# A change to a kernel

A Trainium2 kernel in raw Bass. Each change is traced through the code before it is run; then its result is given, and at the end why.

## The inputs

From the reference program:

~~~python
kernel_name = 'mk_lm_tower_d2_tok_ids256_r4_27cbf0'
~~~

The reference program's inputs, by name, type and shape:

~~~text
x: int32 [64, 256]
L0_tok_emb_2: float32 [125000, 64]
L0_tok_emb_3: float32 [125000, 64]
L0_tok_emb_4: float32 [125000, 64]
L0_attn_gamma: float32 [64]
L0_attn_beta: float32 [64]
L0_attn_Wq: float32 [64, 256]
L0_attn_Wk: float32 [64, 256]
L0_attn_Wv: float32 [64, 256]
L0_attn_Wg: float32 [64, 256]
L0_attn_bg: float32 [256]
L0_attn_Wo: float32 [256, 64]
L0_attn_bo: float32 [64]
L0_ffn_ln1_w: float32 [64]
L0_ffn_ln2_w: float32 [64]
L0_ffn_wq: float32 [64, 64]
L0_ffn_wk: float32 [32, 64]
L0_ffn_wv: float32 [32, 64]
L0_ffn_wo: float32 [64, 64]
L0_ffn_router_w: float32 [8, 64]
L0_ffn_w1: float32 [8, 170, 64]
L0_ffn_w2: float32 [8, 64, 170]
L0_ffn_w3: float32 [8, 170, 64]
L1_attn_W_in: float32 [64, 256]
L1_attn_conv_k: float32 [4, 128]
L1_attn_conv_b: float32 [128]
L1_attn_W_x: float32 [128, 144]
L1_attn_W_dt: float32 [16, 128]
L1_attn_b_dt: float32 [128]
L1_attn_A_log: float32 [128, 64]
L1_attn_D_param: float32 [128]
L1_attn_W_out: float32 [128, 64]
L1_ffn_Wr: float32 [64, 64]
L1_ffn_br: float32 [64]
L1_ffn_W1: float32 [64, 64, 128]
L1_ffn_b1: float32 [64, 128]
L1_ffn_W2: float32 [64, 128, 64]
L1_ffn_b2: float32 [64, 64]
~~~

## The kernel

This version passes the check below. Parts that the changes do not touch are left out, as marked.

~~~python
import math
from contextlib import ExitStack
import concourse.bass as bass
from concourse import mybir
F32 = mybir.dt.float32
BF16 = mybir.dt.bfloat16
I32 = mybir.dt.int32
U32 = mybir.dt.uint32
ALU = mybir.AluOpType
ACT = mybir.ActivationFunctionType
AX_X = mybir.AxisListType.X
P = 128
SEQ, LEN, D = 64, 256, 64
TILES = SEQ * LEN // P
VOCAB, PRIME = 125000, 31
LN_EPS, RMS_EPS = 1e-5, 1e-6
class Kit:
# ... lines 18 to 23 left out
    def sb(self, ctx, name, shape, dt=F32):
        return ctx.enter_context(self.nc.sbuf_tensor(name, shape, dt))
    def ps(self, ctx, name, shape, dt=F32):
        return ctx.enter_context(self.nc.psum_tensor(name, shape, dt))
# ... lines 28 to 31 left out
    def block(self, ctx, last=False):
# ... lines 33 to 39 left out
            def _(sp):
                for handle in done[0::5]:
                    sp.sem_clear(handle)
            @block.gpsimd
            def _(pool):
                for handle in done[1::5]:
                    pool.sem_clear(handle)
            @block.scalar
            def _(act):
                for handle in done[2::5]:
                    act.sem_clear(handle)
            @block.vector
            def _(dve):
                for handle in done[3::5]:
                    dve.sem_clear(handle)
            @block.tensor
            def _(pe):
                for handle in done[4::5]:
                    pe.sem_clear(handle)
    def hold(self, eng, sem, value):
        eng.wait_ge(sem, value)
        eng.sem_inc(self.held, 1)
def bcast(ap, n):
    return ap.unsqueeze(2).to_broadcast([ap.shape[0], ap.shape[1], n])
def embed_and_logits(nc, kit, a, H, YT, LOGITS):
    G = 8
    STEPS = TILES // G
    with ExitStack() as c:
        sb = lambda n, s, d=F32: kit.sb(c, n, s, d)
# ... lines 69 to 74 left out
        rows = sb("rows", [P, 3, TILES], U32)
# ... lines 76 to 83 left out
        ident = sb("ident1", [P, P])
# ... lines 85 to 92 left out
        tok_in, w_in, rows_ready, cleared = sem("tok_in"), sem("w_in"), sem("rows_ready"), sem("cleared")
# ... lines 94 to 97 left out
        block = kit.block(c)
        @block.sync
        def _(sp):
            sp.wait_ge(zero_ready, 1)
            sp.dma_start(tok_i[0:64, 4:260], a["x"]).then_inc(tok_in, 16)
            sp.dma_start(tok_i[64:128, 3:259], a["x"]).then_inc(tok_in, 16)
            sp.dma_start(ident[:], a["ident"]).then_inc(w_in, 16)
            sp.dma_start(wqk[:], a["attn_wqk"]).then_inc(w_in, 16)
            sp.dma_start(gb[:], a["attn_gb"]).then_inc(w_in, 16)
# ... lines 107 to 236 left out
def row_softmax(nc, kit, a, LOGITS, MIX):
    scale = 1.0 / (32 ** 0.5) / (LEN ** 0.5)
    with ExitStack() as c:
        sb = lambda n, s, d=F32: kit.sb(c, n, s, d)
        sem = lambda n: kit.sem(c, n)
        ident = sb("ident2", [P, P])
# ... lines 243 to 246 left out
        w_in, lmax, expd, twice_ready, t_done = sem("w_in2"), sem("lmax"), sem("expd"), sem("twice_ready"), sem("t_done2")
        block = kit.block(c)
        @block.sync
        def _(sp):
            sp.dma_start(ident[:], a["ident"]).then_inc(w_in, 16)
# ... lines 252 to 270 left out
        def _(act):
            act.wait_ge(lmax, 1)
            act.activation(prob[:], prob[:], ACT.Exp, scale=scale).then_inc(expd, 1)
        @block.tensor
        def _(pe):
            pe.wait_ge(w_in, 16)
            pe.wait_ge(twice_ready, 1)
            for p in range(4):
                tr = pe.transpose(ps_t[:, p, :], twice[:, p, :, :].rearrange("p k s -> p (k s)"), ident[:])
            tr.then_inc(t_done, 1)
def row_attention_out(nc, kit, a, H, YT, MIX, h1):
    N = TILES // 2
    with ExitStack() as c:
        sb = lambda n, s, d=F32: kit.sb(c, n, s, d)
        sem = lambda n: kit.sem(c, n)
        ident = sb("ident3", [P, P])
# ... lines 287 to 300 left out
        w_in, yt_ready, vg_done, v_out, gz_out, sig = (sem(n) for n in ("w_in3", "yt_ready3", "vg_done", "v_out", "gz_out", "sig"))
        o_done, og_out, t_done, ogt_out, h_done, h_out, stored = (sem(n) for n in ("o_done", "og_out", "t_done3", "ogt_out", "h_done", "h_out", "stored3"))
        block = kit.block(c)
        @block.sync
        def _(sp):
            for dst, src in ((ident[:], a["ident"]), (wvg[:], a["attn_wvg"]), (wo[:], a["attn_wo"]),
                             (bg[:], a["attn_bg"].to_broadcast([P, 256])), (bo[:], a["attn_bo"].to_broadcast([P, D]))):
                sp.dma_start(dst, src).then_inc(w_in, 16)
            with sp.Fori(0, N // 2) as i:
                kit.hold(sp, h_out, i * 2 + 2)
                for l2 in range(2):
                    sp.dma_start(h1.rearrange("s (lp l2) d -> l2 s lp d", l2=2)[l2][:, bass.ds(i * 4, 4), :],
                                 H[64 * l2:64 * l2 + 64, bass.ds(i * 4, 4), :]).then_inc(stored, 16)
            sp.wait_ge(stored, 16 * N)
        @block.gpsimd
        def _(pool):
            with pool.Fori(0, N // 2) as i:
                for b in range(2):
                    kit.hold(pool, vg_done, i * 2 + b + 1)
                    pool.tensor_copy(yt[:, b, :], YT[:, bass.ds(i * 2 + b, 1), :].rearrange("p a t -> p (a t)")).then_inc(yt_ready, 1)
        @block.scalar
        def _(act):
# ... lines 323 to 328 left out
            def turned(i, b):
                kit.hold(act, t_done, i * 2 + b + 1)
                act.activation(ogt[:, b].rearrange("p l k t -> p (l k t)"), ps_t[:].rearrange("p l k t -> p (l k t)"), ACT.Copy).then_inc(ogt_out, 1)
# ... lines 332 to 345 left out
        def _(dve):
# ... lines 347 to 351 left out
            def gated(i, b):
# ... lines 353 to 373 left out
        def _(pe):
# ... lines 375 to 394 left out
            def out_rows(i, b):
                kit.hold(pe, ogt_out, i * 2 + b + 1)
                for l in range(2):
                    for k in range(2):
                        mm = pe.matmul(ps_h[:, 2 * b + l, :], ogt[:, b, l, k, :], wo[:, k, :], start=(k == 0), stop=(k == 1))
                mm.then_inc(h_done, 1)
# ... lines 401 to 430 left out
def causal_attention(nc, kit, a, h1, H, X2):
    with ExitStack() as c:
        sb = lambda n, s, d=F32: kit.sb(c, n, s, d)
        sem = lambda n: kit.sem(c, n)
        ident = sb("ident4", [P, P])
        identb = sb("identb4", [P, P], BF16)
# ... lines 437 to 471 left out
        block = kit.block(c)
# ... lines 473 to 482 left out
        def _(sp):
            for dst, src in ((ident[:], a["ident"]), (maskf[:], a["causal"]), (wqkv[:], a["ffn_wqkv"]), (wo[:], a["ffn_wo"]),
                             (ln1[:], a["ffn_ln1"]), (rope[:], a["rope"])):
                sp.dma_start(dst, src).then_inc(s["w_in"], 16)
            with sp.Fori(0, SEQ) as n:
                kit.hold(sp, s["rows_in"], n * 16 + 16)
                sp.dma_start(H[:, bass.ds(n * 2, 2), :], h1.rearrange("s (two p) d -> p (s two) d", p=P)[:, bass.ds(n * 2, 2), :]).then_inc(s["rows_in"], 16)
            sp.wait_ge(s["rows_in"], 16 * SEQ + 16)
# ... lines 491 to 504 left out
        def _(dve):
# ... lines 506 to 511 left out
            dve.sem_inc(s["exps"], 1)
# ... lines 513 to 518 left out
            def step(b, par, tail=True, middle=True, head=True):
# ... lines 520 to 526 left out
                if head:
# ... lines 528 to 530 left out
                    dve.tensor_scalar(var[:, 1], st[:, 2], (1 + RMS_EPS) / D, RMS_EPS * LN_EPS, ALU.mult, ALU.add).then_inc(s["var_ready"], 1)
# ... lines 532 to 554 left out
        def _(act):
            act.wait_ge(s["w_in"], 96)
            act.wait_ge(s["zeroed"], 1)
            def step(b, par, tail=True, middle=True, head=True):
                n = b + 2
                if tail:
                    kit.hold(act, s["t_done"], b * 3 + 1)
                    act.activation(ET[:, 0], ps_t[:, 0], ACT.Copy).then_inc(s["t_outa"], 1)
                if middle:
                    kit.hold(act, s["v_done"], b + 2)
                    act.activation(v[:, 1 - par].rearrange("p t (h w) -> p t h w", h=4)[:, :, :, 0:16],
                                   ps_a[:, 0:2 * D].rearrange("p (t h c) -> p t h c", t=2, h=4), ACT.Copy).then_inc(s["v_out"], 1)
                if tail:
                    kit.hold(act, s["rwt_done"], b + 1)
                    act.activation(rwt[:], ps_b[0:64, LEN:2 * LEN], ACT.Copy).then_inc(s["rwt_out"], 1)
                if head:
                    kit.hold(act, s["ht_done"], n + 1)
                    act.activation(ht[:], ps_a[0:64, 0:LEN], ACT.Copy, scale=ln1[:]).then_inc(s["ht_out"], 1)
                if tail:
                    kit.hold(act, s["t_done"], b * 3 + 3)
                    act.activation(ET[:, 2], ps_t[:, 0], ACT.Copy).then_inc(s["t_outa"], 1)
                if middle:
# ... lines 577 to 583 left out
                    e.then_inc(s["exps"], 1)
            steps(act, step)
        @block.tensor
        def _(pe):
            pe.wait_ge(s["w_in"], 96)
            pe.wait_ge(s["mask_ready"], 1)
            skip = dict(skip_group_check=True)
# ... lines 591 to 614 left out
            def step(b, par, tail=True, middle=True, head=True):
# ... lines 616 to 641 left out
                if tail:
# ... lines 643 to 646 left out
                    for t, g, keys in ((0, 0, 0), (1, 1, 0), (1, 2, 1)):
                        for h in range(4):
                            mm = pe.matmul(ps_b[0:64, P * t:P * t + P], v[:, par, keys, 64 * h:64 * h + 64], ET[:, g, h, :],
                                           start=(g < 2 and h == 0), stop=(g != 1 and h == 3), **skip)
                    mm.then_inc(s["y_done"], 1)
                if head:
                    kit.hold(pe, s["q_out"], n + 1)
                    project(1)
                if tail:
                    kit.hold(pe, s["yt_out"], b + 1)
                    for t in range(2):
                        mm = pe.matmul(ps_b[:, 384 + 64 * t:448 + 64 * t], yt[:, P * t:P * t + P], wo[:], start=True, stop=True)
                    mm.then_inc(s["o_done"], 1)
            steps(pe, step)
def dense_experts(nc, kit, a, H, X2):
# ... lines 662 to 678 stand in the diff
        spreadf = sb("spreadf", [24, ROWS])
        spread = sb("spread", [24, ROWS], BF16)
        iota = sb("iota5", [P, T, NE])
        iotai = sb("iotai5", [P, T, NE], I32)
        sq = sb("sq5", [P, T, D])
# ... lines 684 to 731 stand in the diff
                x = X2[:, bass.ds(n * T, T), :]
                pool.tensor_tensor(sq[:], x, x, ALU.mult).then_inc(s["sq_ready"], 1)
            def addends(i):
# ... lines 735 to 921 stand in the diff
                for t in range(T):
                    mm = pe.transpose(ps_r[:, P * t:P * t + P], fl[:, t].rearrange("p k d -> p (k d)"), ident[:])
                mm.then_inc(s["flt_done"], 1)
# ... lines 925 to 986 stand in the diff
    PIECES = SC // 2
    TC = SC * LEN // P
    W = 2 * LEN
    CW = SC * LEN
    NS, DI, RANK = 64, 128, 16
    GROUP = 4
    with ExitStack() as c:
        sb = lambda n, s, d=F32: kit.sb(c, n, s, d)
        sem = lambda n: kit.sem(c, n)
        ident = sb("ident6", [P, P])
        w_in = sb("w_in6w", [D, 2 * DI])
        w_x = sb("w_x6", [DI, RANK + 2 * NS])
        w_dt = sb("w_dt6", [RANK, DI])
# ... lines 1000 to 1002 left out
        before = sb("before6", [NS, NS])
# ... lines 1004 to 1021 left out
        S = sb("S6", [DI, SC, LEN])
# ... lines 1023 to 1043 left out
        ps_x = [kit.ps(c, f"ps_x6{b}", [P, W]) for b in range(2)]
        ps_i = [kit.ps(c, f"ps_i6{b}", [P, W]) for b in range(2)]
        ps_g = kit.ps(c, "ps_g6", [P, W])
# ... lines 1047 to 1053 left out
        block = kit.block(c)
# ... lines 1055 to 1059 left out
        def _(sp):
            for dst, src in ((ident[:], a["ident"]), (w_in[:], a["mb_win"]), (w_x[:], a["mb_wx"]), (w_dt[:], a["mb_wdt"]),
                             (w_out[:], a["mb_wout"]), (chan[:], a["mb_chan"]), (A[:], a["mb_alog"]), (before[:], a["before"])):
                sp.dma_start(dst, src).then_inc(s["w_in"], 16)
            with sp.Fori(0, CHUNKS) as ch:
# ... lines 1065 to 1071 left out
                with sp.Fori(0, NS // GROUP ** 2) as far:
                    with sp.If(far * GROUP ** 2 < count):
                        with sp.Fori(0, GROUP) as mid:
                            with sp.If((far * GROUP + mid) * GROUP < count):
                                with sp.Fori(0, GROUP) as near:
                                    k = (far * GROUP + mid) * GROUP + near
                                    with sp.If(k < count):
                                        state = sp.value_load(todo_i[0:1, bass.ds(k, 1)], min_val=0, max_val=NS - 1)
                                        for j, dst, name in ((0, Bb, "b"), (1, Cb, "c")):
                                            kit.hold(sp, s[name + "_free"], done + k + 1)
                                            row = bc_dram[j, bass.ds(state, 1), bass.ds(ch * CW, CW)]
                                            sp.dma_start(flat(dst[:]), row.to_broadcast([DI, CW])).then_inc(s[name + "_in"], 16)
        @block.gpsimd
        def _(pool):
# ... lines 1086 to 1089 left out
            def roots(ch):
                kit.hold(pool, s["var_ready"], ch + 1)
                pool.tensor_tensor(rs[:], var[:], half[:], ALU.pow).then_inc(s["rs_ready"], 1)
# ... lines 1093 to 1109 left out
        def _(act):
# ... lines 1111 to 1113 left out
            with act.Fori(0, CHUNKS) as ch:
                def count(p):
                    return ch * PIECES + p + 1
                def two(p):
# ... lines 1118 to 1183 left out
        def _(dve):
# ... lines 1185 to 1205 left out
                dve.tensor_scalar(var[:], st[:, 2], 1.0 / D, LN_EPS, ALU.mult, ALU.add).then_inc(s["var_ready"], 1)
# ... lines 1207 to 1209 left out
            with dve.Fori(0, CHUNKS) as ch:
                for p in range(PIECES):
                    two = slice(2 * p, 2 * p + 2)
# ... lines 1213 to 1285 left out
                for p in range(PIECES):
                    two = slice(2 * p, 2 * p + 2)
                    dve.tensor_tensor(yg[:, two], Y[:, two], Gt[:, two], ALU.mult).then_inc(s["yg_ready"], 1)
                for g in range(2):
                    kit.hold(dve, s["o_done"], ch * 2 + g + 1)
                    rows = H[:, bass.ds(ch * TC + g * (TC // 2), TC // 2), :]
# ... lines 1292 to 1358 left out
    NE, HID = 64, 128
# ... lines 1360 to 1369 left out
def route_and_scatter(nc, kit, a, H, GATE, SLOT, OWNER, xs, SLOTS):
    NE, T = 64, 8
    STEPS = TILES // T
    G = 8
    Z = 2048
    with ExitStack() as c:
        sb = lambda n, s, d=F32: kit.sb(c, n, s, d)
        sem = lambda n: kit.sem(c, n)
        X = sb("X9", [P, TILES, D])
        ident = sb("ident9", [P, P])
        wr = sb("wr9", [D + 1, NE])
# ... lines 1381 to 1399 left out
        lg = sb("lg9", [P, 2, T, NE])
        top = sb("top9", [P, T, 8])
        topi = sb("topi9", [P, T, 8], U32)
        hot = sb("hot9", [P, 2, T, NE])
        both = sb("both9", [P, T, NE], BF16)
# ... lines 1405 to 1421 left out
        rows = sb("rows9", [P, 2, G, D])
        slot_now = sb("slot_now9", [P, 2, 2, G], U32)
        ps_x = kit.ps(c, "ps_x9", [P, T * P])
        ps_l = kit.ps(c, "ps_l9", [P, 512])
        ps_r = kit.ps(c, "ps_r9", [P, 512])
# ... lines 1427 to 1432 left out
        block = kit.block(c)
        @block.sync
        def _(sp):
            for dst, src in ((ident[:], a["ident"]), (wr[:], a["moe1_wr"]), (prior_f[:], a["prior"])):
                sp.dma_start(dst, src).then_inc(s["w_in"], 16)
            sp.wait_ge(s["ready"], 1)
            per = P * Z // D
            for j in range(SLOTS * P // per):
                sp.dma_start(xs[j * per:(j + 1) * per, :].rearrange("(p r) d -> p (r d)", p=P), zero[:]).then_inc(s["cleared"], 16)
# ... lines 1442 to 1473 left out
        def _(act):
            act.wait_ge(s["ready"], 1)
            def step(n, b):
                kit.hold(act, s["xt_done"], n + 1)
                for half_ in range(2):
                    cols = slice(half_ * (T * P // 2), (half_ + 1) * (T * P // 2))
# ... lines 1480 to 1508 left out
                dve.tensor_scalar(var[:], st[:, 2], 1.0 / D, LN_EPS, ALU.mult, ALU.add).then_inc(s["var_ready"], 1)
# ... lines 1510 to 1595 left out
        def _(pe):
            pe.wait_ge(s["w_in"], 48)
            pe.wait_ge(s["ready"], 2)
            skip = dict(skip_group_check=True)
# ... lines 1600 to 1610 left out
            def ranks(n, later=True):
# ... lines 1612 to 1615 left out
                for t in range(T):
                    src, to = (seen_b[:], T) if t == 0 else (both[:, t - 1], T - t)
# ... lines 1618 to 1635 left out
def run_experts(nc, kit, a, OWNER, xs, ys, SLOTS):
    NE, HID, T, BUF = 64, 128, 4, 4
    GROUPS = SLOTS // T
    with ExitStack() as c:
        sb = lambda n, s, d=F32: kit.sb(c, n, s, d)
        sem = lambda n: kit.sem(c, n)
        ident = sb("ident10", [P, P])
# ... lines 1643 to 1648 left out
        ps_x = kit.ps(c, "ps_x10", [P, 2, T * P])
# ... lines 1650 to 1655 left out
        block = kit.block(c)
# ... lines 1657 to 1669 left out
        def _(act):
            def rows(g, b):
                kit.hold(act, s["t_done"], g + BUF + 1)
                act.activation(xt[0:D, b], ps_x[0:D, b, :], ACT.Copy).then_inc(s["xt_out"], 1)
            def hidden(g, b):
                kit.hold(act, s["h_done"], g + 1)
                act.activation(h[:, b], ps_h[:, b], ACT.Relu).then_inc(s["h_out"], 1)
# ... lines 1677 to 1699 left out
        def _(dve):
# ... lines 1701 to 1707 left out
            def out_rows(g, b):
                kit.hold(dve, s["y_done"], g + BUF + 1)
                dve.tensor_copy(y[:, b], ps_y[:, b, 0:T * D].rearrange("p (t d) -> p t d", t=T)).then_inc(s["y_out"], 1)
# ... lines 1711 to 1717 left out
        def _(pe):
            pe.wait_ge(s["w_in"], 16)
            pe.wait_ge(s["ready"], 1)
            skip = dict(skip_group_check=True)
# ... lines 1722 to 1726 left out
            def hidden(g, use, b):
                kit.hold(pe, s["xt_out"], g + 1)
                kit.hold(pe, s["w_got"][b], use * (16 * T) + 16 * T)
                for t in range(T):
                    mm = pe.matmul(ps_h[:, b % 2, P * t:P * t + P], w[0:D + 1, b, t, 0:HID], xt[:, b % 2, P * t:P * t + P], start=True, stop=True)
                mm.then_inc(s["h_done"], 1)
            def down(g, b):
                kit.hold(pe, s["h_out"], g + 1)
                kit.hold(pe, s["y_out"], g + 1)
                pe.matmul(ps_y[:, b % 2, 0:T * D].rearrange("p (t d) -> p t d", t=T), bias[:], w[:, b, :, 0:D], start=True, stop=False, **skip)
                for t in range(T):
                    mm = pe.matmul(ps_y[:, b % 2, D * t:D * t + D], h[:, b % 2, P * t:P * t + P], w[:, b, t, HID:HID + D], start=False, stop=True, **skip)
                mm.then_inc(s["y_done"], 1)
# ... lines 1740 to 1756 left out
def combine(nc, kit, H, GATE, SLOT, ys, out):
    T = 8
    STEPS = TILES // T
    with ExitStack() as c:
        sb = lambda n, s, d=F32: kit.sb(c, n, s, d)
# ... lines 1762 to 1764 left out
        acc = sb("acc11", [P, 2, 2, T, D])
        picked = kit.indirect["fetched"]
        free, ready = sem("free11"), sem("ready11")
        stored = [sem("stored11_0"), sem("stored11_1")]
        block = kit.block(c, last=True)
        @block.gpsimd
        def _(pool):
            with pool.Fori(0, STEPS // 2) as i:
                for b in range(2):
                    kit.hold(pool, free, i * 2 + b + 1)
                    pool.tensor_copy(now[:, b], SLOT[:, :, bass.ds((i * 2 + b) * T, T)])
                    pool.drain()
                    for t in range(T):
                        for j in range(2):
                            pool.indirect_dma_start(got[:, b, j, t, :], None, ys,
                                                    bass.IndirectOffsetOnAxis(ap=now[:, b, j, t:t + 1], axis=0)).then_inc(picked[b], 16)
        @block.vector
        def _(dve):
            dve.sem_inc(free, 2)
            dve.sem_inc(stored[0], 16)
            dve.sem_inc(stored[1], 16)
            with dve.Fori(0, STEPS // 2) as i:
                for b in range(2):
# ... lines 1788 to 1792 left out
                    dve.tensor_tensor(acc[:, b, 1], got[:, b, 1], bcast(GATE[:, 1, here], D), ALU.mult).then_inc(free, 1)
# ... lines 1794 to 1796 left out
                    dve.tensor_tensor(acc[:, b, 0], acc[:, b, 0], H[:, here, :], ALU.add).then_inc(ready, 1)
        @block.sync
        def _(sp):
            o = out.rearrange("s (two p) d -> p (s two) d", p=P)
            with sp.Fori(0, STEPS // 2) as i:
                for b in range(2):
                    n = i * 2 + b
                    kit.hold(sp, ready, n + 1)
                    sp.dma_start(o[:, bass.ds(n * T, T), :], acc[:, b, 0]).then_inc(stored[b], 16)
            for b in range(2):
                sp.wait_ge(stored[b], 16 * (STEPS // 2 + 1))
def build(nc, a, out):
    h1 = nc.dram_tensor("h1", (SEQ, LEN, D), F32).ap()
    with ExitStack() as top:
        kit = Kit(nc, top)
        with ExitStack() as c:
            H = kit.sb(c, "H_rows", [P, TILES, D])
# ... lines 1814 to 1819 left out
        H = kit.sb(top, "H", [P, TILES, D])
# ... lines 1821 to 1827 left out
def kernel(**inputs):
# ... lines 1829 to 1833 left out
    feed = {"x": w["x"], "emb2": w["L0_tok_emb_2"], "emb3": w["L0_tok_emb_3"], "emb4": w["L0_tok_emb_4"],
# ... lines 1835 to 1841 left out
    feed["attn_gb"] = np.tile(np.stack([w["L0_attn_gamma"], w["L0_attn_beta"]], 1), (2, 1))
# ... lines 1843 to 1849 left out
    def heads(wt, kv):
        o = np.zeros((2, 64, 4, 32), f32)
        for h in range(4):
            rows = wt[(h // 2 if kv else h) * 16:][:16]
            o[0, :, h, :16] = rows.T
            o[1, :, h, :8], o[1, :, h, 8:16] = rows[8:].T, rows[:8].T
        return o.reshape(2, 64, 128)
    wq, wk = heads(w["L0_ffn_wq"], False), heads(w["L0_ffn_wk"], True)
    wv = np.repeat(w["L0_ffn_wv"].reshape(2, 16, 64), 2, axis=0).reshape(64, 64).T
    feed["ffn_wqkv"] = np.concatenate([wq[0], wq[1], wk[0], wk[1], wv], 1)
    feed["ffn_wo"] = w["L0_ffn_wo"].T
    feed["ffn_ln1"] = w["L0_ffn_ln1_w"].reshape(64, 1)
    feed["ffn_ln2"] = np.tile(w["L0_ffn_ln2_w"].reshape(64, 1), (2, 1))
    freq = 1.0 / 10000.0 ** (np.arange(0, 16, 2, dtype=f32) / 16)
    ang = np.outer(np.arange(256, dtype=f32), freq).astype(f32)
    rope = np.zeros((4, 32, 2, 256), f32)
    rope[:, :8, 0] = rope[:, 8:16, 0] = np.cos(ang).T
# ... lines 1867 to 1874 stand in the diff
    feed["moe0_wr"] = w["L0_ffn_router_w"].T
    feed["moe0_spread"] = np.tile(np.repeat(np.eye(8, dtype=f32), 170, axis=1), (3, 1))
    feed["mb_win"], feed["mb_wx"] = w["L1_attn_W_in"], w["L1_attn_W_x"]
    feed["mb_wdt"], feed["mb_wout"] = w["L1_attn_W_dt"], w["L1_attn_W_out"]
    feed["mb_chan"] = np.concatenate([w["L1_attn_conv_k"].T, np.stack([w["L1_attn_conv_b"], w["L1_attn_b_dt"], w["L1_attn_D_param"]], 1)], 1)
    feed["mb_alog"] = w["L1_attn_A_log"]
    feed["before"] = np.triu(np.ones((64, 64), f32), 1)
    feed["moe1_wr"] = np.concatenate([w["L1_ffn_Wr"], w["L1_ffn_br"][None]], 0)
    moe1 = np.zeros((64, 128, 192), f32)
    moe1[:, :64, :128], moe1[:, 64, :128] = w["L1_ffn_W1"], w["L1_ffn_b1"]
    moe1[:, 65, :64], moe1[:, :, 128:] = w["L1_ffn_b2"], w["L1_ffn_W2"]
    feed["moe1_w"] = moe1
    feed["prior"] = np.triu(np.ones((128, 128), f32), 1)
    nc = _bacc.Bacc("TRN2", target_bir_lowering=False, num_devices=1)
# ... lines 1889 to 1897 left out
~~~

## The check

Each version is built for the chip and then run in the instruction-level simulator with its race detector on. The run must end, and the outputs must be finite and agree with the reference within bounds. A version can fail by a data race, a semaphore race, a deadlock, NaN or inf, wrong values, a read of memory that it has not written, or a refusal by the build. The simulator fills memory that was never written with NaN and refuses most reads of bytes that still belong to an earlier tile.

## Change 1, to the kernel above

~~~diff
--- before.py
+++ after.py
@@ -662,17 +662,19 @@
     NE, HID = 8, 170
     ROWS = NE * HID
     CH = -(-ROWS // P)
+    LAST = CH - 1
+    PAIRS = LAST // 2
     T = 4
     BLOCKS = TILES // T
     W = T * P
+    SL = 4
     size = [min(P, ROWS - P * j) for j in range(CH)]
     with ExitStack() as c:
         sb = lambda n, s, d=F32: kit.sb(c, n, s, d)
         sem = lambda n: kit.sem(c, n)
         ident = sb("ident5", [P, P])
-        identb = sb("identb5", [P, P], BF16)
-        wide_w = sb("wide_w5", [P, ROWS])
-        w_split = sb("w_split5", [P, 2, 3, ROWS], BF16)
+        fold = sb("fold5", [P, D])
+        w13 = sb("w13_5", [P, ROWS])
         w2 = sb("w2_5", [P, CH, D])
         wr = sb("wr_5", [64, NE])
         ln2 = sb("ln2", [P, 1])
@@ -684,48 +686,52 @@
         st = sb("st5", [P, T])
         var = sb("var5", [P, T])
         half = sb("half5", [P, T])
-        euler = sb("euler5", [P, T, NE])
         rs = sb("rs5", [P, T])
         fl = sb("fl5", [P, T, 2, D])
-        flt = sb("flt", [P, W])
-        xa = sb("xa5", [P, 2, W], BF16)
-        xb = sb("xb5", [P, 2, W], BF16)
+        flt = sb("flt", [P, 2, W])
         lg = sb("lg5", [P, T, NE])
-        pr = sb("pr5", [P, T, NE])
+        top = sb("top5", [P, T, 8])
+        gap = sb("gap5", [P, T, 8])
+        th = sb("th5", [P, T, 8])
+        es = sb("es5", [P, 3, T, 8])
+        topi = sb("topi5", [P, T, 8], U32)
+        topf = sb("topf5", [P, T, 2])
         m = sb("m5", [P, 4, T])
-        top = sb("top5", [P, T, 8])
-        topi = sb("topi5", [P, T, 8], U32)
-        topf = sb("topf5", [P, T, 8])
+        tp = sb("tp5", [P, T, 2])
+        gt = sb("gt5", [P, T, 2])
         hot = sb("hot5", [P, 2, T, NE])
         wt = sb("wt5", [P, T, NE])
-        rest = sb("rest5", [P, 2, T, NE])
-        w3b = sb("w3b", [P, T, 3, NE], BF16)
+        rest = sb("rest5", [P, T, NE])
+        wb = sb("wb5", [P, 2, T, NE], BF16)
+        w3 = sb("w3_5", [P, T, 3, NE])
         wtt = sb("wtt", [24, 2, W], BF16)
-        gate = sb("gate5", [P, 2, W])
-        up = sb("up5", [P, 2, W])
-        hid = sb("hid5", [P, 2, W])
+        gate = sb("gate5", [P, SL, W])
+        up = sb("up5", [P, SL, W])
+        wide_s = sb("wide5", [P, SL, W])
+        hid = sb("hid5", [P, SL, W])
+        od = sb("od5", [P, W])
         acc = sb("acc5", [P, T, D])
-        ps_u = kit.ps(c, "ps_u", [P, 2, 2, W])
-        ps_w = kit.ps(c, "ps_w", [P, W])
-        ps_d = kit.ps(c, "ps_d", [P, 512])
-        ps_r = kit.ps(c, "ps_r", [P, W])
-        ps_x = kit.ps(c, "ps_x", [P, 1024], BF16)
-        names = ("w_in ready sq_ready var_ready fl_ready flt_done flt_out router lg_ready exp_done w_ready wtt_done wtt_out "
-                 "ups split acc_ready x0_out half_ready wide gated hidden down out").split()
+        ps_g = kit.ps(c, "ps_g5", [P, 2, W])
+        ps_u = kit.ps(c, "ps_u5", [P, 3, W])
+        ps_w = kit.ps(c, "ps_w5", [P, W])
+        ps_d = kit.ps(c, "ps_d5", [P, W])
+        ps_r = kit.ps(c, "ps_r5", [P, W])
+        names = ("w_in ready sq_ready var_ready fl_ready flt_done flt_out router lg_out gap_ready th_ready w_ready wtt_done wtt_out "
+                 "ups gated upped wide wide_out hid_p hid_d down od_out o_done acc_ready out").split()
         s = {n: sem(n + "_5") for n in names}
         block = kit.block(c)
         @block.sync
         def _(sp):
-            for dst, src in ((ident[:], a["ident"]), (w2[:], a["moe0_w2"]), (wr[:], a["moe0_wr"]), (ln2[:], a["ffn_ln2"]), (spreadf[:], a["moe0_spread"])):
+            for dst, src in ((ident[:], a["ident"]), (w2[:], a["moe0_w2"]), (wr[:], a["moe0_wr"]), (ln2[:], a["ffn_ln2"]),
+                             (spreadf[:], a["moe0_spread"]), (w13[:], a["moe0_w13"])):
                 sp.dma_start(dst, src).then_inc(s["w_in"], 16)
-            for j, name in enumerate(("moe0_w1", "moe0_w3")):
-                if j:
-                    sp.wait_ge(s["half_ready"], 1)
-                sp.dma_start(wide_w[:], a[name]).then_inc(s["w_in"], 16)
+        def taken(j, i):
+            return i * LAST + (LAST + j - SL + 1 if j >= SL else {0: 9, 1: 10, 2: 7, 3: 8}[j])
+        def spent(j, i):
+            return i * (PAIRS + 1) + (PAIRS + 1 + (j - SL) // 2 + 1 if j >= SL else {0: 5, 1: 5, 2: 6, 3: 4}[j])
         @block.gpsimd
         def _(pool):
             pool.memset(half[:], -0.5)
-            pool.memset(euler[:], math.e)
             pool.iota(iotai[:], pattern=[[0, T], [1, NE]], base=0, channel_multiplier=0).then_inc(s["ready"], 1)
             pool.drain()
             def squares(n):
@@ -735,187 +741,193 @@
                 kit.hold(pool, s["out"], i + 1)
                 rows = bass.ds(i * T, T)
                 pool.tensor_tensor(acc[:], X2[:, rows, :], H[:, rows, :], ALU.add).then_inc(s["acc_ready"], 1)
-            def split(n, b):
-                kit.hold(pool, s["x0_out"], n + 1)
-                pool.drain()
-                pool.tensor_tensor(flt[64:P], flt[64:P], xa[64:P, b], ALU.subtract)
-                pool.drain()
-                pool.tensor_copy(xa[64:P, b], flt[64:P])
-                pool.drain()
-                pool.tensor_tensor(xb[64:P, b], flt[64:P], xa[64:P, b], ALU.subtract).then_inc(s["split"], 1)
-                pool.drain()
-            def flat_rows(n):
+            def flat_rows(n, later=True):
                 kit.hold(pool, s["var_ready"], n + 1)
                 pool.tensor_tensor(rs[:], var[:], half[:], ALU.pow)
                 pool.drain()
+                if later:
+                    kit.hold(pool, s["flt_done"], n)
                 x = X2[:, bass.ds(n * T, T), :]
                 pool.tensor_tensor(fl[:, :, 0], x, bcast(rs[:], D), ALU.mult)
                 pool.tensor_tensor(fl[:, :, 1], x, bcast(rs[:], D), ALU.mult).then_inc(s["fl_ready"], 1)
-            def exps(n):
-                kit.hold(pool, s["lg_ready"], n + 1)
-                pool.tensor_tensor(pr[:], euler[:], lg[:], ALU.pow).then_inc(s["exp_done"], 1)
-            def block_of(i, b):
-                flat_rows(i + 1)
-                exps(i + 1)
-                split(i + 1, 1 - b)
-                addends(i)
+            def hidden(i, j):
+                r, k = slice(0, size[j]), j % SL
+                kit.hold(pool, s["upped"], i * CH + j + 3)
+                kit.hold(pool, s["wide_out"], i * LAST + j + 1)
+                kit.hold(pool, s["down"], spent(j, i))
+                pool.tensor_tensor(hid[r, k], up[r, k], wide_s[r, k], ALU.mult).then_inc(s["hid_p"], 1)
+            def block_of(i, two=True, three=True):
+                for j in range(LAST):
+                    hidden(i, j)
+                    if j == 2 and two:
+                        flat_rows(i + 2)
+                    if j == 7:
+                        addends(i)
+                    if j == 8 and three:
+                        squares(i + 3)
             squares(0)
-            flat_rows(0)
-            exps(0)
-            split(0, 0)
+            flat_rows(0, later=False)
             squares(1)
-            with pool.Fori(0, BLOCKS // 2 - 1) as i:
-                for b in range(2):
-                    block_of(i * 2 + b, b)
-                    squares(i * 2 + b + 2)
-            block_of(BLOCKS - 2, 0)
-            addends(BLOCKS - 1)
+            flat_rows(1)
+            squares(2)
+            with pool.Fori(0, BLOCKS - 3) as i:
+                block_of(i)
+            block_of(BLOCKS - 3, three=False)
+            block_of(BLOCKS - 2, two=False, three=False)
+            block_of(BLOCKS - 1, two=False, three=False)
         @block.vector
         def _(dve):
             dve.wait_ge(s["w_in"], 96)
             dve.wait_ge(s["ready"], 1)
             dve.sem_inc(s["out"], 1)
-            dve.tensor_copy(identb[:], ident[:])
+            dve.sem_inc(s["gated"], 2)
+            dve.sem_inc(s["upped"], 2)
+            dve.sem_inc(s["hid_p"], LAST)
+            dve.sem_inc(s["down"], PAIRS + 1)
+            dve.sem_inc(s["hid_d"], 1)
+            dve.sem_inc(s["od_out"], 1)
+            dve.tensor_tensor(fold[:], ident[:, 0:D], ident[:, D:P], ALU.add)
             dve.tensor_copy(spread[:], spreadf[:])
             dve.tensor_copy(iota[:], iotai[:]).then_inc(s["ready"], 1)
             dve.drain()
-            for j in range(2):
-                if j:
-                    dve.wait_ge(s["w_in"], 112)
-                w0, w1, w2_ = w_split[:, j, 0], w_split[:, j, 1], w_split[:, j, 2]
-                dve.tensor_copy(w0, wide_w[:])
-                dve.drain()
-                dve.tensor_tensor(wide_w[:], wide_w[:], w0, ALU.subtract)
-                dve.drain()
-                dve.tensor_copy(w1, wide_w[:])
-                dve.drain()
-                dve.tensor_tensor(w2_[0:64], wide_w[0:64], w1[0:64], ALU.subtract)
-                dve.tensor_copy(w2_[64:P], w0[64:P])
-                dve.drain()
-                dve.sem_inc(s["half_ready"], 1)
             def variance(n):
                 kit.hold(dve, s["sq_ready"], n + 1)
                 dve.tensor_reduce(st[:], sq[:], AX_X, ALU.add)
                 dve.drain()
                 dve.tensor_scalar(var[:], st[:], 1.0 / D, RMS_EPS, ALU.mult, ALU.add).then_inc(s["var_ready"], 1)
-            def shifted(n):
+            def ranked(n):
                 kit.hold(dve, s["router"], n + 1)
-                dve.tensor_copy(lg[:], ps_r[:, 0:T * NE].rearrange("p (t e) -> p t e", e=NE))
-                dve.drain()
-                dve.tensor_reduce(m[:, 0], lg[:], AX_X, ALU.max)
-                dve.drain()
-                dve.tensor_tensor(lg[:], lg[:], bcast(m[:, 0], NE), ALU.subtract).then_inc(s["lg_ready"], 1)
-            def shares(n):
-                kit.hold(dve, s["exp_done"], n + 1)
-                dve.tensor_reduce(m[:, 1], pr[:], AX_X, ALU.add)
-                dve.drain()
-                dve.reciprocal(m[:, 2], m[:, 1])
-                dve.drain()
-                dve.tensor_tensor(pr[:], pr[:], bcast(m[:, 2], NE), ALU.mult)
-                dve.drain()
-            def best(n):
+                dve.tensor_copy(lg[:], ps_r[:, 0:T * NE].rearrange("p (t e) -> p t e", e=NE)).then_inc(s["lg_out"], 1)
+                dve.drain()
                 for t in range(T):
-                    dve.max(top[:, t], pr[:, t])
-                dve.drain()
+                    dve.max(top[:, t], lg[:, t])
+                dve.drain()
+                dve.tensor_tensor(gap[:], top[:], bcast(top[:, :, 0], 8), ALU.subtract).then_inc(s["gap_ready"], 1)
                 for t in range(T):
-                    dve.max_index(topi[:, t], top[:, t], pr[:, t])
-                dve.tensor_tensor(m[:, 1], top[:, :, 0], top[:, :, 1], ALU.add)
-                dve.drain()
-            def chosen(n):
-                dve.tensor_scalar(m[:, 2], m[:, 1], 1e-9, None, ALU.add)
-                dve.tensor_copy(topf[:], topi[:])
-                dve.drain()
-                dve.reciprocal(m[:, 3], m[:, 2])
+                    dve.max_index(topi[:, t], top[:, t], lg[:, t])
+            def powers(n):
+                kit.hold(dve, s["th_ready"], n + 1)
+                dve.tensor_scalar(es[:, 0], th[:], -1.0, 1.0, ALU.mult, ALU.add)
+                dve.tensor_scalar(es[:, 1], th[:], 1.0, None, ALU.add)
+                dve.drain()
+                dve.reciprocal(es[:, 2], es[:, 0])
+                dve.tensor_copy(topf[:], topi[:, :, 0:2])
+                dve.drain()
+                dve.tensor_tensor(es[:, 0], es[:, 1], es[:, 2], ALU.mult)
                 for j in range(2):
                     dve.tensor_tensor(hot[:, j], iota[:], topf[:, :, j:j + 1].to_broadcast([P, T, NE]), ALU.is_equal)
                 dve.drain()
+            def shares(n):
+                dve.tensor_reduce(m[:, 0], es[:, 0], AX_X, ALU.add)
+                dve.drain()
+                dve.reciprocal(m[:, 1], m[:, 0])
+                dve.drain()
+                dve.tensor_tensor(tp[:], es[:, 0, :, 0:2], bcast(m[:, 1], 2), ALU.mult)
+                dve.drain()
+                dve.scalar_tensor_tensor(m[:, 2], tp[:, :, 0], 1e-9, tp[:, :, 1], ALU.add, ALU.add)
+                dve.drain()
+                dve.reciprocal(m[:, 3], m[:, 2])
+                dve.drain()
+                dve.tensor_tensor(gt[:], tp[:], bcast(m[:, 3], 2), ALU.mult)
+                dve.drain()
             def weights(n):
-                dve.tensor_tensor(hot[:, 0], hot[:, 0], hot[:, 1], ALU.add)
-                dve.tensor_tensor(wt[:], pr[:], bcast(m[:, 3], NE), ALU.mult)
-                dve.drain()
-                dve.tensor_tensor(wt[:], wt[:], hot[:, 0], ALU.mult)
+                for j in range(2):
+                    dve.tensor_tensor(hot[:, j], hot[:, j], gt[:, :, j:j + 1].to_broadcast([P, T, NE]), ALU.mult)
+                dve.drain()
+                dve.tensor_tensor(wt[:], hot[:, 0], hot[:, 1], ALU.add)
+                dve.drain()
+                dve.tensor_copy(wb[:, 0], wt[:])
                 dve.drain()
             def parts(n):
-                dve.tensor_copy(w3b[:, :, 0], wt[:])
-                dve.drain()
-                dve.tensor_tensor(rest[:, 0], wt[:], w3b[:, :, 0], ALU.subtract)
-                dve.drain()
-                dve.tensor_copy(w3b[:, :, 1], rest[:, 0])
-                dve.drain()
-                dve.tensor_tensor(rest[:, 1], rest[:, 0], w3b[:, :, 1], ALU.subtract)
-                dve.drain()
-                dve.tensor_copy(w3b[:, :, 2], rest[:, 1]).then_inc(s["w_ready"], 1)
-            def hidden(n, j, b):
-                r, buf = slice(0, size[j]), (j + b) % 2
-                kit.hold(dve, s["gated"], n * CH + j + 1)
-                dve.tensor_tensor(up[r, buf], ps_u[r, buf, 1], gate[r, buf], ALU.mult)
-                dve.drain()
-                kit.hold(dve, s["wide"], n * CH + j + 1)
-                dve.tensor_tensor(hid[r, buf], ps_w[r], up[r, buf], ALU.mult).then_inc(s["hidden"], 1)
+                dve.tensor_copy(w3[:, :, 0], wb[:, 0])
+                dve.tensor_tensor(rest[:], wt[:], wb[:, 0], ALU.subtract)
+                dve.drain()
+                dve.tensor_copy(wb[:, 1], rest[:])
+                dve.drain()
+                dve.tensor_copy(w3[:, :, 1], wb[:, 1])
+                dve.tensor_tensor(w3[:, :, 2], rest[:], wb[:, 1], ALU.subtract).then_inc(s["w_ready"], 1)
+            def hidden(i, j, b):
+                r, k = slice(0, size[j]), j % SL
+                kit.hold(dve, s["gated"], i * CH + j + 3)
+                kit.hold(dve, s["hid_p"], taken(j, i))
+                dve.tensor_tensor(up[r, k], ps_u[r, j % 3], gate[r, k], ALU.mult).then_inc(s["upped"], 1)
+                if j == LAST:
+                    dve.drain()
+                    kit.hold(dve, s["wide"], i * CH + j + 1)
+                    kit.hold(dve, s["down"], spent(j, i))
+                    dve.tensor_tensor(hid[r, k], ps_w[r], up[r, k], ALU.mult).then_inc(s["hid_d"], 1)
+            def gathered(i):
+                kit.hold(dve, s["down"], (i + 2) * (PAIRS + 1))
+                dve.tensor_copy(od[:], ps_d[:]).then_inc(s["od_out"], 1)
             def output(i):
                 rows = H[:, bass.ds(i * T, T), :]
                 kit.hold(dve, s["acc_ready"], i + 1)
-                kit.hold(dve, s["down"], i + 1)
-                dve.tensor_tensor(rows, acc[:], ps_d[:, 0:T * D].rearrange("p (t d) -> p t d", t=T), ALU.add).then_inc(s["out"], 1)
-            def block_of(i, b, before=True, after=True):
+                kit.hold(dve, s["o_done"], i + 1)
+                dve.tensor_tensor(rows, acc[:], ps_r[:, 0:T * D].rearrange("p (t d) -> p t d", t=T), ALU.add).then_inc(s["out"], 1)
+            def block_of(i, b, before=True, after=True, two=True):
                 for j in range(CH):
                     hidden(i, j, b)
-                    if j == 0 and before:
+                    if before and j == 2:
+                        gathered(i - 1)
+                    if before and j == 6:
                         output(i - 1)
+                    if two and j == 1:
+                        variance(i + 2)
                     if after:
-                        {0: variance, 3: shifted, 4: shares, 5: best, 6: chosen, 7: weights, 8: parts}.get(j, lambda n: None)(i + 1)
+                        {3: ranked, 5: powers, 7: shares, 8: weights, 9: parts}.get(j, lambda n: None)(i + 1)
             variance(0)
-            shifted(0)
-            for piece in (shares, best, chosen, weights, parts):
+            variance(1)
+            for piece in (ranked, powers, shares, weights, parts):
                 piece(0)
             block_of(0, 0, before=False)
-            with dve.Fori(0, BLOCKS // 2 - 1) as i:
+            with dve.Fori(0, BLOCKS // 2 - 2) as i:
+                block_of(i * 2 + 1, 1)
+                block_of(i * 2 + 2, 0)
+            block_of(BLOCKS - 3, 1)
+            block_of(BLOCKS - 2, 0, two=False)
+            block_of(BLOCKS - 1, 1, after=False, two=False)
+            gathered(BLOCKS - 1)
+            output(BLOCKS - 1)
+        @block.scalar
+        def _(act):
+            act.wait_ge(s["w_in"], 96)
+            def flat_at(n, b):
+                kit.hold(act, s["flt_done"], n + 1)
+                act.activation(flt[:, b], ps_r[:], ACT.Copy, scale=ln2[:]).then_inc(s["flt_out"], 1)
+            def curve(n):
+                kit.hold(act, s["gap_ready"], n + 1)
+                act.activation(th[:], gap[:], ACT.Tanh, scale=0.5).then_inc(s["th_ready"], 1)
+            def turned(n, b):
+                kit.hold(act, s["wtt_done"], n + 1)
+                act.activation(wtt[:, b], ps_r[0:24, :], ACT.Copy).then_inc(s["wtt_out"], 1)
+            def block_of(i, b, after=True):
+                for j in range(CH):
+                    r, k = slice(0, size[j]), j % SL
+                    kit.hold(act, s["ups"], i * CH + j + 1)
+                    act.activation(gate[r, k], ps_g[r, (j + b) % 2], ACT.Silu).then_inc(s["gated"], 1)
+                    if j != LAST:
+                        kit.hold(act, s["wide"], i * CH + j + 1)
+                        kit.hold(act, s["hid_p"], taken(j, i))
+                        act.activation(wide_s[r, k], ps_w[r], ACT.Copy).then_inc(s["wide_out"], 1)
+                    if after:
+                        if j == 1:
+                            flat_at(i + 1, 1 - b)
+                        if j == 4:
+                            curve(i + 1)
+                        if j == LAST:
+                            turned(i + 1, 1 - b)
+            flat_at(0, 0)
+            curve(0)
+            turned(0, 0)
+            block_of(0, 0)
+            with act.Fori(0, BLOCKS // 2 - 1) as i:
                 block_of(i * 2 + 1, 1)
                 block_of(i * 2 + 2, 0)
             block_of(BLOCKS - 1, 1, after=False)
-            output(BLOCKS - 1)
-        @block.scalar
-        def _(act):
-            act.wait_ge(s["w_in"], 112)
-            def flat_at(n):
-                kit.hold(act, s["flt_done"], n + 1)
-                act.activation(flt[:], ps_r[:], ACT.Copy, scale=ln2[:]).then_inc(s["flt_out"], 1)
-                act.drain()
-            def whole(b):
-                act.activation(xa[:, b], flt[:], ACT.Copy)
-            def lower(b):
-                act.activation(xb[0:64, b], flt[0:64], ACT.Copy).then_inc(s["x0_out"], 1)
-            def turned(n, b):
-                kit.hold(act, s["wtt_done"], n + 1)
-                act.activation(wtt[:, b], ps_x[0:24, 0:W], ACT.Copy).then_inc(s["wtt_out"], 1)
-            def block_of(i, n, b):
-                for j in range(CH):
-                    r, buf = slice(0, size[j]), (j + b) % 2
-                    kit.hold(act, s["ups"], i * CH + j + 1)
-                    act.activation(gate[r, buf], ps_u[r, buf, 0], ACT.Silu).then_inc(s["gated"], 1)
-                    if n is not None:
-                        if j == 2:
-                            flat_at(n)
-                        if j == 3:
-                            whole(1 - b)
-                        if j == 4:
-                            lower(1 - b)
-                        if j == 10:
-                            turned(n, 1 - b)
-            flat_at(0)
-            whole(0)
-            lower(0)
-            turned(0, 0)
-            with act.Fori(0, BLOCKS // 2 - 1) as i:
-                block_of(i * 2, i * 2 + 1, 0)
-                block_of(i * 2 + 1, i * 2 + 2, 1)
-            block_of(BLOCKS - 2, BLOCKS - 1, 0)
-            block_of(BLOCKS - 1, None, 1)
         @block.tensor
         def _(pe):
-            pe.wait_ge(s["w_in"], 112)
+            pe.wait_ge(s["w_in"], 96)
             pe.wait_ge(s["ready"], 2)
-            pe.wait_ge(s["half_ready"], 2)
             skip = dict(skip_group_check=True)
             def turn_rows(n):
                 kit.hold(pe, s["fl_ready"], n + 1)
@@ -925,62 +937,80 @@
             def router(n, b):
                 kit.hold(pe, s["flt_out"], n + 1)
                 for t in range(T):
-                    mm = pe.matmul(ps_r[:, NE * t:NE * t + NE], flt[0:64, P * t:P * t + P], wr[:], start=True, stop=True)
+                    mm = pe.matmul(ps_r[:, NE * t:NE * t + NE], flt[0:64, b, P * t:P * t + P], wr[:], start=True, stop=True)
                 mm.then_inc(s["router"], 1)
             def turn_weights(n):
                 kit.hold(pe, s["w_ready"], n + 1)
                 for t in range(T):
-                    mm = pe.transpose(ps_x[0:24, P * t:P * t + P], w3b[:, t].rearrange("p k e -> p (k e)"), identb[:])
+                    mm = pe.transpose(ps_r[0:24, P * t:P * t + P], w3[:, t].rearrange("p k e -> p (k e)"), ident[:])
                 mm.then_inc(s["wtt_done"], 1)
             def ups(i, j, b):
                 r = slice(0, size[j])
                 cols = slice(P * j, P * j + size[j])
-                for which in range(2):
-                    for part, x in ((0, xa), (1, xa), (2, xb)):
-                        mm = pe.matmul(ps_u[r, (j + b) % 2, which], w_split[:, which, part, cols], x[:, b], start=(part == 0), stop=(part == 2))
-                mm.then_inc(s["ups"], 1)
+                kit.hold(pe, s["gated"], i * CH + j + 1)
+                kit.hold(pe, s["upped"], i * CH + j + (1 if j < 2 else 0))
+                pe.matmul(ps_g[r, (j + b) % 2], w13[0:64, cols], flt[0:64, b], start=True, stop=True)
+                pe.matmul(ps_u[r, j % 3], w13[64:P, cols], flt[64:P, b], start=True, stop=True).then_inc(s["ups"], 1)
             def wide(i, j, b):
                 r = slice(0, size[j])
+                if j:
+                    kit.hold(pe, s["wide_out"], i * LAST + j)
+                else:
+                    kit.hold(pe, s["hid_d"], i + 1)
                 pe.matmul(ps_w[r], spread[:, P * j:P * j + size[j]], wtt[:, b], start=True, stop=True).then_inc(s["wide"], 1)
-            def block_of(i, n, b):
+            def down(i, k):
+                if k == 0:
+                    kit.hold(pe, s["od_out"], i + 1)
+                if k == PAIRS:
+                    kit.hold(pe, s["hid_d"], i + 2)
+                else:
+                    kit.hold(pe, s["hid_p"], i * LAST + LAST + 2 * k + 2)
+                for j in range(2 * k, min(2 * k + 2, CH)):
+                    q = slice(64 * (j % 2), 64 * (j % 2) + 64)
+                    r = slice(0, size[j])
+                    mm = pe.matmul(ps_d[q], w2[r, j, :], hid[r, j % SL], start=(k == 0), stop=(j >= LAST - 1), **skip)
+                mm.then_inc(s["down"], 1)
+            def out_rows(i):
+                kit.hold(pe, s["od_out"], i + 2)
+                for t in range(T):
+                    mm = pe.matmul(ps_r[:, D * t:D * t + D], od[:, P * t:P * t + P], fold[:], start=True, stop=True)
+                mm.then_inc(s["o_done"], 1)
+            def block_of(i, b, before=True, after=True):
                 for j in range(CH):
-                    if j + 1 < CH:
-                        ups(i, j + 1, b)
-                    elif n is not None:
-                        kit.hold(pe, s["split"], n + 1)
-                        ups(n, 0, 1 - b)
-                    kit.hold(pe, s["hidden"], i * CH + j + 1)
-                    if j + 1 < CH:
-                        wide(i, j + 1, b)
-                    elif n is not None:
-                        kit.hold(pe, s["wtt_out"], n + 1)
-                        wide(n, 0, 1 - b)
                     if j == 0:
-                        kit.hold(pe, s["out"], i + 1)
-                    r = slice(0, size[j])
-                    for t in range(T):
-                        mm = pe.matmul(ps_d[:, D * t:D * t + D], hid[r, (j + b) % 2, P * t:P * t + P], w2[r, j, :],
-                                       start=(j == 0 and t == 0), stop=(j == CH - 1 and t == T - 1), **skip)
-                    if n is not None:
-                        if j == 1:
-                            turn_rows(n)
+                        kit.hold(pe, s["flt_out"], i + 1)
+                    ups(i, j, b)
+                    if j == 0:
+                        kit.hold(pe, s["wtt_out"], i + 1)
+                    wide(i, j, b)
+                    if before and j == 1:
+                        down(i - 1, PAIRS - 1)
+                    if before and j == 2:
+                        down(i - 1, PAIRS)
+                    if j >= SL and j % 2 == 0:
+                        down(i, (j - SL) // 2)
+                    if after:
+                        if j == 0:
+                            turn_rows(i + 1)
                         if j == 2:
-                            router(n, 1 - b)
-                        if j == 9:
-                            turn_weights(n)
-                mm.then_inc(s["down"], 1)
+                            router(i + 1, 1 - b)
+                        if j == LAST:
+                            turn_weights(i + 1)
+                    if before and j == 5:
+                        if after:
+                            kit.hold(pe, s["lg_out"], i + 2)
+                        out_rows(i - 1)
             turn_rows(0)
             router(0, 0)
             turn_weights(0)
-            pe.wait_ge(s["split"], 1)
-            ups(0, 0, 0)
-            pe.wait_ge(s["wtt_out"], 1)
-            wide(0, 0, 0)
+            block_of(0, 0, before=False)
             with pe.Fori(0, BLOCKS // 2 - 1) as i:
-                block_of(i * 2, i * 2 + 1, 0)
-                block_of(i * 2 + 1, i * 2 + 2, 1)
-            block_of(BLOCKS - 2, BLOCKS - 1, 0)
-            block_of(BLOCKS - 1, None, 1)
+                block_of(i * 2 + 1, 1)
+                block_of(i * 2 + 2, 0)
+            block_of(BLOCKS - 1, 1, after=False)
+            down(BLOCKS - 1, PAIRS - 1)
+            down(BLOCKS - 1, PAIRS)
+            out_rows(BLOCKS - 1)
 UNDERFLOW = -104.0
 def mamba(nc, kit, a, H, bc_dram):
     CHUNKS, SC = 8, 8
@@ -1867,8 +1897,7 @@
     rope[:, :8, 1], rope[:, 8:16, 1] = -np.sin(ang).T, np.sin(ang).T
     feed["rope"] = rope.reshape(128, 2, 256)
     feed["causal"] = np.where(np.tril(np.ones((128, 128), bool)), 0.0, NEG).astype(f32)
-    feed["moe0_w1"] = np.tile(w["L0_ffn_w1"].reshape(1360, 64).T, (2, 1))
-    feed["moe0_w3"] = np.tile(w["L0_ffn_w3"].reshape(1360, 64).T, (2, 1))
+    feed["moe0_w13"] = np.concatenate([w["L0_ffn_w1"].reshape(1360, 64).T, w["L0_ffn_w3"].reshape(1360, 64).T], 0)
     w2 = np.zeros((11 * 128, 64), f32)
     w2[:1360] = w["L0_ffn_w2"].transpose(0, 2, 1).reshape(1360, 64)
     feed["moe0_w2"] = w2.reshape(11, 128, 64).transpose(1, 0, 2)
~~~

### Trace

1. The hunks of the diff, in order.
 - Constants: `LAST`=10, `PAIRS`=5, `SL`=4 join CH=11, T=4, BLOCKS=32, W=512; the last chunk has 80 rows. `w13` and `fold` replace the bf16 weight split.
 - Buffers: `flt` gets two slots, `gate/up/wide_s/hid` four, `od` is new. PSUM is ps_g (2), ps_u (3), ps_w, ps_d, ps_r.
 - Sync: six loads. `taken` and `spent` are slot counts.
 - Pool: the final product `hidden`; flat rows run two blocks ahead.
 - Vector: priming increments, softmax through tanh, `gathered`, `output`.
 - Scalar: `wide_s` copy, `curve`, `flat_at`, `turned`.
 - Tensor: two K=64 matmuls per chunk, paired `down`, `out_rows`.
 - Host: `moe0_w13`.

2. Space and legality. PSUM is 2+3+1+1+1 = 8 banks of 512 fp32, exactly full. SBUF loses `w_split` (16,320 bytes), `xa`, `xb`, and gains about 24 KiB, so growth is small. Pool's `hidden` reads `up` and `wide_s`, both SBUF; it never touches PSUM, which the Trainium skill's PSUM page forbids. Six loads give `w_in` 96, the value every engine waits for.

3. Do two row tiles write one bank? `w13[0:64]` goes only to ps_g, `w13[64:P]` only to ps_u; ps_w, ps_d and ps_r take operands starting at partition 0. No bank sees two row tiles.

4. ps_g: `s["gated"], i * CH + j + 1`, primed 2. Global chunk g brings it to g+3, so chunk 11i+j waits for chunk 11i+j−2. 11 is odd and b alternates, so `(j + b) % 2` alternates across blocks too.

5. ps_u, slot j%3: `i * CH + j + (1 if j < 2 else 0)`, primed 2. For j≥3 this is chunk j−3 done. At j=0 the slot's last user is chunk 9 of the block before, g=11i−2, count 11i+1: equal. At j=1 it is chunk 10, count 11i+2: equal. At j=2 it is chunk 8, and 11i+2 is stricter than needed.

6. Does Scalar overwrite `gate` early, having no `upped` wait? It waits for `ups`, which followed the tensor queue's `upped` wait. Slot 2 at j=2 was last read at j=10, count 11i+2: exactly that wait. Slots 0 and 1 need 11i and 11i+1, with 11i+1 and 11i+2 waited. For j≥4 chunk j−3 covers j−4. It closes, narrowly at j=2.

7. `up` and `wide_s`, `hid_p` primed 10. `taken` for j≥4 is 10i+10+j−3, Pool's chunk j−4 done. For j=0..3 the preceding users are 8, 9, 6 (for Pool), 7: counts 10i+9, 10, 7, 8, as the dictionary has. Chunk 10 of `up` is read by Vector itself; its `hid_d` is waited for in `wide(i, 0)`, ahead of `ups(i, 2)`, and through `ups` and `gated` that reaches Vector's wait before the j=2 write.

8. `hid`, `down` primed 6. `spent` for j≥4 is 6i+6+(j−4)//2+1, the pair holding chunk j−4. For j=0,1 pair 4 gives 6i+5; j=2 follows chunk 10, pair 5, 6i+6; j=3 follows chunk 7, pair 3, 6i+4. For Vector's j=10: pair 3, holding chunk 6, same slot 2. Producer side: `i * LAST + LAST + 2 * k + 2` means chunk 2k+1 finished; pair 5 waits `hid_d` i+2, primed 1.

9. ps_w: wide j≥1 waits `wide_out` 10i+j, the copy of j−1; wide 0 waits `hid_d` i+1, Vector's read of chunk 10. Both follow the last reader.

10. ps_d: `start=(k == 0)` fires on j=0 in partitions 0–63 and j=1 in 64–127. The skill's PSUM page makes the cleared region the bank times the written quadrants, so the second start spares the first. Pair 0 waits `od_out` i+1, after `gathered(i-1)`; `gathered` waits 6(i+2), all six pairs. `od` is next overwritten after Vector has met `o_done`, in `output` one block before.

11. ps_r has five uses. Block i: `turn_rows(i+1)` follows `wtt_out` i+1; `flat_at` reads; `router` waits `flt_out`; `ranked` reads and raises `lg_out` to i+2; `out_rows(i-1)` waits that; `output(i-1)` reads at j=6; `turn_weights(i+1)` waits `w_ready`, raised at j=9 of the same Vector stream, with drains between. Block 31 lacks the `lg_out` wait, but `wtt_out` 32 precedes it. The final `out_rows` waits `od_out` 33, behind `output(30)`.

12. `flt` and `wtt`: slot 1−b was last read by tensor work of block i−1; `flt_done` and `wtt_done` come later in that queue, whose matmuls complete in program order by the skill's TensorE page. `w3` for i+1 is written after `hidden(i, 0)`, itself behind `ups(i, 0)`, behind `turn_weights(i)`.

13. Pool rows: `flat_rows(n)` waits `flt_done` n before rewriting `fl`. `squares(n)` follows `flat_rows(n-1)`, so `sq` was reduced and `var` consumed. Coverage: squares 0–2 plus i+3 for i=0..28 reaches 31; rows 0, 1 plus i+2 for i≤29 reaches 31; variance 0, 1 plus i+2 for blocks 0..29 reaches 31. The Scalar and Tensor loops run blocks 0, 1..30, 31.

14. Is there a cycle? Tensor j=4 needs Pool chunk 1, which needs pair 4 of the block before, issued at j=1. Pool's `flat_rows(i+2)` needs `turn_rows(i+1)`, issued at j=0. `addends(i)` at j=7 needs `output(i-1)`, which needs `out_rows` at j=5. Vector's chunk 10 needs pair 3, issued ahead of `turn_weights`. `turn_weights` needs `parts` at Vector j=9, which needs only `ups(9)` and Pool chunk 5, behind pair 0. Each wait points to earlier issues.

15. Can priming be confused with real increments? All come from Vector before its first `ready` increment. Scalar's first `gated` needs `ups`, behind `gated`≥1; Pool's first `hid_p` needs `upped`≥3; the first `down` needs `od_out`. Each real increment follows priming.

16. Values: with th=tanh(gap/2), (1+th)/(1−th) is exp(gap), and gap≤0 keeps the divisor at least 1. Sorted top-8 of eight logits contains all, so the sum is the softmax denominator. `fold` adds the two 64-row halves. The third bf16 part is rounded in `wtt`. Rounding differences stay near fp32 level; nothing infinite arises.

17. The same-engine chains in `powers`, `shares`, `weights` and `parts` have a drain before each dependent read. How `a` maps feed names stands in left-out lines.

18. Forecast: no fault found. The riskiest access is Scalar's `gate` write without its own reader wait, closed by `kit.hold(pe, s["upped"], i * CH + j + (1 if j < 2 else 0))`. A pass is expected.

Verdict before the run: it passes the check (chance of passing: 85 in 100).

### Result

The version passed the check.

## Why change 1 passed

A near version failed with a data race:

~~~text
PsumBankConflict: PSUM bank conflict (core 0): PE WRITE(ps_w5) and the earlier Activation READ(ps_w5) both use PSUM bank 5, partitions 0-31, and nothing orders them: the earlier instruction is Activation instruction #1142 and engine PE is only synchronized with Activation instructions through #1140.
Prior Instruction I-3433 : ACT Activation out=[dt.float32@wide5_set:[[2048, 128], [1, 512]]] in=[dt.float32@ps_w5_set:[[512, 128], [1, 512]], 0, 1, 0] func=ActivationFunctionType.Copy  update:S[wide_out_5]++1
[cut]
~~~

From that version to this one:

~~~diff
--- before.py
+++ after.py
@@ -718,5 +718,5 @@
         ps_r = kit.ps(c, "ps_r5", [P, W])
         names = ("w_in ready sq_ready var_ready fl_ready flt_done flt_out router lg_out gap_ready th_ready w_ready wtt_done wtt_out "
-                 "ups gated upped wide wide_free wide_out hid_p hid_d down od_out o_done acc_ready out").split()
+                 "ups gated upped wide wide_out hid_p hid_d down od_out o_done acc_ready out").split()
         s = {n: sem(n + "_5") for n in names}
         block = kit.block(c)
@@ -785,5 +785,5 @@
             dve.sem_inc(s["hid_p"], LAST)
             dve.sem_inc(s["down"], PAIRS + 1)
-            dve.sem_inc(s["wide_free"], 1)
+            dve.sem_inc(s["hid_d"], 1)
             dve.sem_inc(s["od_out"], 1)
             dve.tensor_tensor(fold[:], ident[:, 0:D], ident[:, D:P], ALU.add)
@@ -857,5 +857,4 @@
                     kit.hold(dve, s["down"], spent(j, i))
                     dve.tensor_tensor(hid[r, k], ps_w[r], up[r, k], ALU.mult).then_inc(s["hid_d"], 1)
-                    dve.sem_inc(s["wide_free"], 1)
             def gathered(i):
                 kit.hold(dve, s["down"], (i + 2) * (PAIRS + 1))
@@ -911,5 +910,4 @@
                         kit.hold(act, s["hid_p"], taken(j, i))
                         act.activation(wide_s[r, k], ps_w[r], ACT.Copy).then_inc(s["wide_out"], 1)
-                        act.sem_inc(s["wide_free"], 1)
                     if after:
                         if j == 1:
@@ -956,5 +954,8 @@
             def wide(i, j, b):
                 r = slice(0, size[j])
-                kit.hold(pe, s["wide_free"], i * CH + j + 1)
+                if j:
+                    kit.hold(pe, s["wide_out"], i * LAST + j)
+                else:
+                    kit.hold(pe, s["hid_d"], i + 1)
                 pe.matmul(ps_w[r], spread[:, P * j:P * j + size[j]], wtt[:, b], start=True, stop=True).then_inc(s["wide"], 1)
             def down(i, k):
@@ -962,5 +963,5 @@
                     kit.hold(pe, s["od_out"], i + 1)
                 if k == PAIRS:
-                    kit.hold(pe, s["hid_d"], i + 1)
+                    kit.hold(pe, s["hid_d"], i + 2)
                 else:
                     kit.hold(pe, s["hid_p"], i * LAST + LAST + 2 * k + 2)
~~~

The easiest place to break is PSUM bank 5, `ps_w`: one bank, rewritten by every `wide` and read by Scalar for chunks 0 to 9 and by Vector for chunk 10. The next matmul must wait until that read has completed.

The passing code puts the increment on the reader itself: `act.activation(wide_s[r, k], ps_w[r], ACT.Copy).then_inc(s["wide_out"], 1)`, and `wide` waits for `i * LAST + j`. Chunk j−1 of block i brings `wide_out` to exactly 10i+j. For j=0, `hid_d`, carried by Vector's product and primed 1, reaches i+1 after block i−1.

The near version waited on `wide_free`, raised by a separate `act.sem_inc(s["wide_free"], 1)` behind the same activation. The PSUM page supplies the rule: semaphore ops are sequencer instructions, which wait for earlier instructions to be dispatched, not completed. The message agrees: the read of `ps_w5` is Activation #1142, and PE is synchronized only through #1140. The separate `dve.sem_inc(s["wide_free"], 1)` had likely the same weakness; the message does not name that pair. The pass shows no conflict in the simulator; the chip was not run.

The trace in hindsight. The forecast was right. Step 9 decided it: its counts 10i+j and i+1 are correct. It does not say that the increments ride on the reading instructions, which is what the near run turns on.

Step 2, "96, the value every engine waits for": only Vector, Scalar and Tensor wait for `w_in`; Pool has no such wait and reads none of the loaded tensors, so the slip is harmless.

Step 11, "ps_r has five uses": four matmul groups write it (`turn_rows`, `router`, `out_rows`, `turn_weights`), each read once, eight accesses in all.

Step 14, "needs only `ups(9)` and Pool chunk 5": before `parts`, Vector's stream also waits on `router`, `th_ready`, `acc_ready` and `o_done`, among others.

The pass settles the deadlock doubt and step 16's numerical closeness. Step 17 left the feed names open; the pass settles that too.

To carry over. When a change gives a reused PSUM bank a new "free" wait, check both the count and that the increment is attached to the reading instruction, or to a later compute instruction or a drain of its engine, rather than issued as a separate `sem_inc` after it with no covering wait or drain between.
